# A change to a kernel

A Trainium2 kernel in Tile for eight cores. Each change is traced through the code before it is run; then its result is given, and at the end why.

## The inputs

From the reference program:

~~~python
kernel_name = 'mk_seq_preln_d1_jaxref_r8_c0f5d7'
_drawn_inputs = setup_float32
def setup_float32(seed: int=0):
    np.random.seed(seed)
    _w = jnp.asarray
    def _L0_attn_setup():
        import jax, jax.numpy as jnp
        import numpy as np
        EPS = 1e-08
        def log_g(x):
            return jnp.where(x >= 0, jnp.log(jax.nn.relu(x) + 0.5 + EPS), -jax.nn.softplus(-x) + EPS)
        key = jax.random.key(0)
        k_x, k_w = jax.random.split(key)
        B, S, D, H = (8, 512, 128, 128)
        x_t = jax.random.normal(k_x, (B, S, D), dtype=jnp.float32)
        std = np.sqrt(2.0 / (5.0 * (3 * H)))
        W = jax.random.normal(k_w, (3 * H, D), dtype=jnp.float32) * std
        return {'x_t': x_t, 'W': W}
    _L0_attn_in = _L0_attn_setup()
    def _L0_ffn_setup():
        import jax, jax.numpy as jnp
        import numpy as np
        B, S, D, E, F = (2, 256, 128, 8, 512)
        key = jax.random.key(0)
        k1, k2, k3, k4 = jax.random.split(key, 4)
        x = jax.random.normal(k1, (B, S, D), dtype=jnp.float32)
        gate_w = jax.random.normal(k2, (E, D), dtype=jnp.float32) * 0.02
        w1 = jax.random.normal(k3, (E, D, F), dtype=jnp.float32) * 0.02
        w2 = jax.random.normal(k4, (E, F, D), dtype=jnp.float32) * 0.02
        return {'x': x, 'gate_w': gate_w, 'w1': w1, 'w2': w2}
    _L0_ffn_in = _L0_ffn_setup()
    _d = {'L0_attn_x_t': _L0_attn_in['x_t'], 'L0_attn_W': _L0_attn_in['W'], 'L0_ffn_gate_w': _L0_ffn_in['gate_w'], 'L0_ffn_w1': _L0_ffn_in['w1'], 'L0_ffn_w2': _L0_ffn_in['w2']}
    _x0 = _d['L0_attn_x_t']
    _d['L0_attn_x_t'] = jax.random.normal(jax.random.fold_in(jax.random.key(0), 1), (16, 256, 128), dtype=_x0.dtype)
    del _x0
    return _d
def setup_float32(seed=0):
    import zlib
    import numpy as np
    out = dict(_drawn_inputs(seed))
    spreads = {}
    factors = {}
    for name, (base, spread) in spreads.items():
        noise = np.random.default_rng([zlib.crc32(name.encode()), seed]).standard_normal(out[name].shape)
        drawn = base * np.exp(spread * noise) if base else spread * noise
        out[name] = jnp.asarray(drawn.astype(out[name].dtype))
    for name, factor in factors.items():
        out[name] = (out[name] * factor).astype(out[name].dtype)
    return out
def setup_inputs():
    return {k: jnp.asarray(v).astype(jnp.bfloat16) for k, v in setup_float32(0).items()}
~~~

## The kernel

This version passes the check below.

~~~python
import concourse.bass as bass
from concourse import mybir
from concourse.libnrt import PhysicalAddress
from concourse.replica_groups import get_dma_mask_from_physical, logical_to_physical_core_id
AF = mybir.ActivationFunctionType
OP = mybir.AluOpType
AX = mybir.AxisListType
BF = mybir.dt.bfloat16
F16 = mybir.dt.float16
F32 = mybir.dt.float32
U32 = mybir.dt.uint32
I32 = mybir.dt.int32
ET = mybir.EngineType
B, S, D, E, F = 16, 256, 128, 8, 512
T = 4
C = 64
NS = E * C
NX = D + E + 1
LN_EPS = 1e-05
EPS = 1e-08
def mask_to_root(arm, r):
    base = arm.logical - arm.logical % 8
    node = arm.node_id_4
    return get_dma_mask_from_physical(logical_to_physical_core_id(base + r, node), logical_to_physical_core_id(base, node))
def input_shard_spec():
    return {"L0_attn_x_t": (("core_a", "core_b", "hbm"), None, None)}
def kernel(tc, ins, outs):
    nc = tc.nc
    out = outs[0]
    x_in = ins["L0_attn_x_t"]
    w_in = ins["L0_attn_W"]
    gw_in = ins["L0_ffn_gate_w"]
    w1_in = ins["L0_ffn_w1"]
    w2_in = ins["L0_ffn_w2"]
    with (
        tc.sbuf_pool(name="const", bufs=1) as cp,
        tc.sbuf_pool(name="work", bufs=4) as wp,
        tc.tile_pool(name="psa", bufs=3, space=bass.MemoryType.PSUM) as psa,
        tc.tile_pool(name="psb", bufs=2, space=bass.MemoryType.PSUM) as psb,
        tc.tile_pool(name="psr", bufs=1, space=bass.MemoryType.PSUM) as psr,
        tc.tile_pool(name="psx", bufs=2, space=bass.MemoryType.PSUM) as psx,
    ):
        x = cp.tile([128, 2, 2, D], BF, name="x")
        w = cp.tile([128, 3, D], BF, name="w")
        gw = cp.tile([E, D], BF, name="gw")
        xv = x_in[:, :, :].rearrange("b (p j) d -> b p j d", j=2)
        nc.sync.dma_start(out=x[:, 0], in_=xv[0])
        nc.scalar.dma_start(out=x[:, 1], in_=xv[1])
        nc.sync.dma_start(out=w[:], in_=w_in[:, :].rearrange("(c p) d -> p c d", p=128))
        nc.scalar.dma_start(out=gw[:], in_=gw_in[:, :])
        w1 = cp.tile([128, E, F], BF, name="w1")
        w2 = cp.tile([128, E, 4, D], BF, name="w2")
        for e in range(0, E, 4):
            nc.sync.dma_start(out=w1[:, e : e + 4], in_=w1_in[e : e + 4, :, :].rearrange("e d f -> d e f"))
            nc.sync.dma_start(out=w2[:, e : e + 4], in_=w2_in[e : e + 4, :, :].rearrange("e (p c) d -> p e c d", c=4))
        eps = cp.tile([128, 1], F32, name="eps")
        mhalf = cp.tile([128, 1], F32, name="mhalf")
        onesb = cp.tile([128, 128], BF, name="onesb")
        ident = cp.tile([128, 128], BF, name="ident")
        identh = cp.tile([128, 128], F16, name="identh")
        aug = cp.tile([128, 2, NX], F32, name="aug")
        tri = cp.tile([128, 128], BF, name="tri")
        iota8 = cp.tile([128, 2, E], F32, name="iota8")
        base = cp.tile([1, 2, E], BF, name="base")
        iotas = cp.tile([128, NS], F16, name="iotas")
        iotap = cp.tile([128, 4], F32, name="iotap")
        every = [cp.tile([128, 8, 2, D], BF, name=f"every{b}") for b in range(2)]
        nc.vector.memset(onesb[:], 1.0)
        nc.vector.memset(eps[:], LN_EPS)
        nc.vector.memset(mhalf[:], -0.5)
        for i in range(2):
            nc.vector.memset(aug[:, i, D + E : NX], (-1.0 if i == 0 else 1.0) / D)
        nc.gpsimd.affine_select(out=ident[:], in_=onesb[:], compare_op=OP.is_equal, fill=0.0, base=0,
                                pattern=[[-1, 128]], channel_multiplier=1)
        nc.gpsimd.affine_select(out=tri[:], in_=onesb[:], compare_op=OP.is_gt, fill=0.0, base=0,
                                pattern=[[1, 128]], channel_multiplier=-1)
        nc.gpsimd.iota(iota8[:], pattern=[[0, 2], [1, E]], base=0, channel_multiplier=0, allow_small_or_imprecise_dtypes=True)
        nc.gpsimd.iota(base[:], pattern=[[0, 2], [C, E]], base=0, channel_multiplier=0, allow_small_or_imprecise_dtypes=True)
        nc.gpsimd.iota(iotas[:], pattern=[[1, NS]], base=0, channel_multiplier=0, allow_small_or_imprecise_dtypes=True)
        nc.gpsimd.iota(iotap[:], pattern=[[2 * C, 4]], base=0, channel_multiplier=1, allow_small_or_imprecise_dtypes=True)
        for b in range(2):
            nc.gpsimd.memset(every[b][:].bitcast(F32), 0.0)
        nc.gpsimd.tensor_copy(aug[:, 0, 0:D], ident[:])
        nc.gpsimd.tensor_copy(identh[:], ident[:])
        wT = cp.tile([128, 3, 128], BF, name="wT")
        st = cp.tile([128, 4, 6], F32, name="st")
        mv = cp.tile([128, 4, 2], F32, name="mv")
        sd = cp.tile([128, 4], F32, name="sd")
        rs = cp.tile([128, 4], F32, name="rs")
        xn = cp.tile([128, 4, D], BF, name="xn")
        xnT = [cp.tile([128, S], BF, name=f"xnT{b}") for b in range(2)]
        sp = [cp.tile([128, 2, S], F32, name=f"sp{b}") for b in range(2)]
        dd = [cp.tile([128, S], F32, name=f"d{b}") for b in range(2)]
        gsum = cp.tile([E, 1], F32, name="gsum")
        gm = cp.tile([E, 1], F32, name="gm")
        gwc = cp.tile([E, D], F32, name="gwc")
        xr = cp.tile([128, 4, 128], F32, name="xr")
        fg = [cp.tile([128, S], F32, name=f"fg{b}") for b in range(2)]
        sh = [cp.tile([128, S], F32, name=f"sh{b}") for b in range(2)]
        gg = [cp.tile([128, S], F32, name=f"gg{b}") for b in range(2)]
        v = [cp.tile([128, S], F32, name=f"v{b}") for b in range(2)]
        hT = [cp.tile([128, S], F32, name=f"hT{b}") for b in range(2)]
        res = [cp.tile([128, 2, D], BF, name=f"res{b}") for b in range(2)]
        m8 = [cp.tile([128, 2, 8], F32, name=f"m8{b}") for b in range(2)]
        i8 = [cp.tile([128, 2, 8], U32, name=f"i8{b}") for b in range(2)]
        mask = [cp.tile([128, 2, E], BF, name=f"mask{b}") for b in range(2)]
        prod = [cp.tile([128, 2, E], F32, name=f"prod{b}") for b in range(2)]
        slot = [cp.tile([128, 2], F32, name=f"slot{b}") for b in range(2)]
        slot16 = [cp.tile([128, 2], F16, name=f"slot16{b}") for b in range(2)]
        nm = [cp.tile([128, 2], F32, name=f"nm{b}") for b in range(2)]
        st2 = [[cp.tile([128, 6], F32, name=f"st2{b}{j}") for j in range(2)] for b in range(2)]
        va = [[cp.tile([128, 2], F32, name=f"va{b}{j}") for j in range(2)] for b in range(2)]
        vs = [[cp.tile([128, 1], F32, name=f"vs{b}{j}") for j in range(2)] for b in range(2)]
        rs2 = [[cp.tile([128, 1], F32, name=f"rs2{b}{j}") for j in range(2)] for b in range(2)]
        xc = [cp.tile([128, 2, D], BF, name=f"xc{b}") for b in range(2)]
        P = [cp.tile([128, 2, NS], BF, name=f"P{b}") for b in range(2)]
        xs = [[cp.tile([128, NS // n], BF, name=f"xs{b}{i}") for i in range(n)] for b, n in ((0, 2), (1, 1))]
        srow = [cp.tile([128, S], F16, name=f"srow{b}") for b in range(2)]
        PT = [[cp.tile([128, S], BF, name=f"PT{b}{q}") for q in range(4)] for b in range(2)]
        warm = cp.tile([128, 1], F32, name="warm")
        def stats(b):
            for j in range(2):
                nc.vector.bn_stats(st[:, 2 * b + j], x[:, b, j])
        def spread(b):
            for j in range(2):
                nc.vector.bn_aggr(mv[:, 2 * b + j], st[:, 2 * b + j])
            bs = slice(2 * b, 2 * b + 2)
            nc.scalar.activation(sd[:, bs], mv[:, bs, 1], AF.Sqrt, bias=eps[:])
        def inverse(b):
            bs = slice(2 * b, 2 * b + 2)
            nc.vector.reciprocal(rs[:, bs], sd[:, bs])
        def normed(b, j, eng, pn):
            t = 2 * b + j
            eng.tensor_scalar(xn[:, t], x[:, b, j], mv[:, t, 0:1], rs[:, t : t + 1], op0=OP.subtract, op1=OP.mult)
            nc.tensor.transpose(pn[:, j], xn[:, t], ident[:])
        def gates(b, pn):
            nc.vector.tensor_copy(xnT[b][:].rearrange("d (p j) -> d j p", j=2), pn[:])
            g = psa.tile([128, 2, S], F32, tag="pa", name="gfi")
            for c in range(2):
                nc.tensor.matmul(g[:, c], lhsT=wT[:, c], rhs=xnT[b][:], start=True, stop=True)
            nc.scalar.activation(sp[b][:], g[:], AF.Softplus, scale=-1.0)
        def drive(b, gh):
            nc.vector.scalar_tensor_tensor(gg[b][:], gh[b][:], 0.5 + EPS, sh[b][:], op0=OP.add, op1=OP.max)
        def weigh(b, eng):
            eng.scalar_tensor_tensor(v[b][:], fg[b][:], 1.0, gg[b][:], op0=OP.subtract, op1=OP.mult)
        def scan(b):
            nc.vector.tensor_tensor_scan(hT[b][:], fg[b][:], v[b][:], 0.0, op0=OP.mult, op1=OP.add)
        def add_state(b):
            for j in range(2):
                hj = hT[b][:].rearrange("d (p j) -> d j p", j=2)[:, j]
                nc.tensor.matmul(x1[b][:, j], lhsT=hj, rhs=aug[:, 1], start=False, stop=j == 1)
        def peak(b):
            for j in range(2):
                nc.vector.max(m8[b][:, j], x1[b][:, j, D : D + E])
        def moments(b, j):
            nc.vector.bn_stats(st2[b][j][:], x1[b][:, j, 0:D])
        def choose(b):
            for j in range(2):
                nc.vector.max_index(i8[b][:, j], m8[b][:, j], x1[b][:, j, D : D + E])
        def variance(b, j):
            nc.vector.bn_aggr(va[b][j][:], st2[b][j][:])
        def rstd(b, j):
            nc.vector.tensor_scalar(vs[b][j][:], va[b][j][:, 1:2], LN_EPS, None, op0=OP.add)
            nc.gpsimd.tensor_tensor(rs2[b][j][:], vs[b][j][:], mhalf[:], op=OP.pow)
        def onehot(b):
            nc.vector.tensor_tensor(mask[b][:], iota8[:], i8[b][:, :, 0:1].to_broadcast([128, 2, E]), op=OP.is_equal)
        t = {}
        def rank(b):
            rk = t["rk", b] = psr.tile([128, 2, E], F32, tag="pr", name="rk")
            nc.tensor.matmul(rk[:], lhsT=onesb[0:1, :], rhs=base[:], start=True, stop=False)
            nc.tensor.matmul(rk[:, 0], lhsT=tri[:], rhs=mask[b][:, 0], start=False, stop=False)
            nc.tensor.matmul(rk[:, 1], lhsT=onesb[:], rhs=mask[b][:, 0], start=False, stop=False)
            nc.tensor.matmul(rk[:, 1], lhsT=tri[:], rhs=mask[b][:, 1], start=False, stop=True)
        def centre(b):
            nc.scalar.copy(nm[b][:], x1[b][:, :, D + E])
            for j in range(2):
                nc.scalar.activation(xc[b][:, j], x1[b][:, j, 0:D], AF.Identity, bias=nm[b][:, j : j + 1])
        def pick(b):
            nc.vector.tensor_tensor(prod[b][:], mask[b][:], t["rk", b][:], op=OP.mult)
        def place(b):
            nc.vector.tensor_reduce(slot[b][:], prod[b][:], axis=AX.X, op=OP.add)
        def place16(b):
            nc.vector.tensor_copy(slot16[b][:], slot[b][:])
        def spread_slots(b):
            psl = t["psl", b] = psr.tile([128, 2, 128], F32, tag="pr", name="psl")
            for j in range(2):
                nc.tensor.matmul(psl[:, j], lhsT=slot16[b][:, j : j + 1].to_broadcast([128, 128]), rhs=identh[:], start=True, stop=True)
        def slotrow(b):
            nc.scalar.copy(srow[b][:], t["psl", b][:].rearrange("p t q -> p (t q)"))
        def sortmat(b, j):
            nc.vector.tensor_scalar(P[b][:, j], iotas[:], slot[b][:, j : j + 1], rs2[b][j][:], op0=OP.is_equal, op1=OP.mult)
        def gather(b, j):
            k = len(xs[b])
            n = NS // k
            for i in range(k):
                if j == 0:
                    t["xs", b, i] = psa.tile([128, n], F32, tag="pa", name="pxs")
            for i in range(k):
                nc.tensor.matmul(t["xs", b, i][:], lhsT=xc[b][:, j], rhs=P[b][:, j, i * n : (i + 1) * n], start=j == 0, stop=j == 1)
        def sorted_rows(b, i, eng):
            if eng is nc.scalar:
                eng.copy(xs[b][i][:], t["xs", b, i][:])
            else:
                eng.tensor_copy(xs[b][i][:], t["xs", b, i][:])
        def unsortmat(b, q):
            nc.vector.tensor_scalar(PT[b][q][:], srow[b][:], iotap[:, q : q + 1], None, op0=OP.is_equal)
        def up(b, q):
            h = t["h", b, q] = psa.tile([128, 2, 4, C], F32, tag="pa", name="h")
            for k in range(2):
                e = 2 * q + k
                n = E // len(xs[b])
                for c in range(4):
                    nc.tensor.matmul(h[:, k, c], lhsT=w1[:, e, c::4], rhs=xs[b][e // n][:, (e % n) * C : (e % n + 1) * C],
                                     start=True, stop=True)
        def act(b, q):
            g = t["g", b, q] = wp.tile([128, 2, 4, C], BF, name="g")
            nc.scalar.activation(g[:], t["h", b, q][:], AF.Gelu)
        def down(b, q):
            o = t["o", b, q] = psb.tile([128, D], F32, tag="pb", name="o")
            for c in range(4):
                for k in range(2):
                    nc.tensor.matmul(o[k * C : (k + 1) * C], lhsT=t["g", b, q][:, k, c], rhs=w2[:, 2 * q + k, c], start=c == 0, stop=c == 3)
        def outb(b, q):
            ob = t["ob", b, q] = wp.tile([128, D], BF, name="ob")
            nc.vector.tensor_copy(ob[:], t["o", b, q][:])
        def back(b, q):
            for j in range(2):
                nc.tensor.matmul(x1[b][:, j, 0:D], lhsT=PT[b][q][:, j * 128 : (j + 1) * 128], rhs=t["ob", b, q][:],
                                 start=False, stop=q == 3 and j == 1, skip_group_check=True)
        def result(b, eng):
            if eng is nc.scalar:
                eng.copy(res[b][:], x1[b][:, :, 0:D])
            else:
                eng.tensor_copy(res[b][:], x1[b][:, :, 0:D])
        def busy(n, pool=psb, tag="pb"):
            pb = pool.tile([128, 512], F32, tag=tag, name="busy")
            for _ in range(n):
                nc.tensor.matmul(pb[:], lhsT=ident[:], rhs=x[:].rearrange("p b j d -> p (b j d)"), start=True, stop=True)
        with tc.manual_schedule(engines={ET.PE, ET.Activation, ET.DVE}):
            pxr = psx.tile([128, 4, 128], BF, tag="px", name="pxr")
            for b in range(2):
                for j in range(2):
                    nc.tensor.transpose(pxr[:, 2 * b + j], x[:, b, j], ident[:])
            pw = psr.tile([128, 3, 128], BF, tag="pr", name="pw")
            for c in range(3):
                nc.tensor.transpose(pw[:, c], w[:, c], ident[:])
            pn = [psb.tile([128, 2, 128], BF, tag="pb", name="pn") for b in range(2)]
            stats(0)
            spread(0)
            stats(1)
            nc.scalar.copy(xr[:], pxr[:])
            inverse(0)
            spread(1)
            nc.scalar.copy(wT[:], pw[:])
            normed(0, 0, nc.vector, pn[0])
            normed(0, 1, nc.vector, pn[0])
            inverse(1)
            normed(1, 0, nc.vector, pn[1])
            normed(1, 1, nc.vector, pn[1])
            gates(0, pn[0])
            gates(1, pn[1])
            nc.vector.tensor_reduce(gsum[:], gw[:], axis=AX.X, op=OP.add)
            nc.vector.tensor_scalar(gm[:], gsum[:], 1.0 / D, None, op0=OP.mult)
            nc.vector.tensor_scalar(gwc[:], gw[:], gm[:], None, op0=OP.subtract)
            gh = [psb.tile([128, S], F32, tag="pb", name="gh") for b in range(2)]
            for b in range(2):
                nc.tensor.matmul(gh[b][:], lhsT=wT[:, 2], rhs=xnT[b][:], start=True, stop=True)
            pg = psr.tile([128, E], F32, tag="pr", name="pg")
            nc.tensor.transpose(pg[:], gwc[:], aug[0:E, 0, 0:E])
            busy(1, psa, "pa")
            nc.vector.tensor_copy(aug[:, 0, D : D + E], pg[:])
            nc.vector.tensor_scalar(aug[:, 1, 0 : D + E], aug[:, 0, 0 : D + E], -1.0, None, op0=OP.mult)
            for b in range(2):
                nc.vector.tensor_tensor(dd[b][:], sp[b][:, 0], sp[b][:, 1], op=OP.subtract)
            x1 = []
            for b in range(2):
                xl = psx.tile([128, 2, NX], F32, tag="px", name="x1")
                for j in range(2):
                    nc.tensor.matmul(xl[:, j], lhsT=xr[:, 2 * b + j], rhs=aug[:, 0], start=j == 0, stop=False)
                x1.append(xl)
            for b in range(2):
                nc.scalar.activation(sh[b][:], gh[b][:], AF.Sigmoid)
            for b in range(2):
                nc.scalar.activation(fg[b][:], dd[b][:], AF.Sigmoid, scale=-1.0)
            nc.scalar.activation(warm[:], eps[:], AF.Gelu)
            drive(0, gh)
            drive(1, gh)
            weigh(0, nc.vector)
            weigh(1, nc.vector)
            scan(0)
            scan(1)
            busy(2, psa, "pa")
            add_state(0)
            add_state(1)
            plan = [
                (19.90, peak, 0), (20.06, moments, 0, 0), (20.26, choose, 0), (20.41, variance, 0, 0), (20.49, moments, 0, 1),
                (20.68, onehot, 0), (20.77, rstd, 0, 0), (20.84, variance, 0, 1), (20.91, peak, 1), (21.06, rstd, 0, 1),
                (21.13, moments, 1, 0), (21.33, choose, 1), (21.48, pick, 0), (21.56, onehot, 1), (21.70, place, 0),
                (21.78, moments, 1, 1), (21.98, sortmat, 0, 0), (22.30, sortmat, 0, 1), (22.63, place16, 0),
                (22.70, variance, 1, 0), (22.78, variance, 1, 1), (22.85, pick, 1), (22.94, rstd, 1, 0), (23.00, rstd, 1, 1),
                (23.08, place, 1), (23.28, place16, 1), (23.70, sortmat, 1, 0), (24.02, unsortmat, 0, 0), (24.20, sortmat, 1, 1),
                (24.53, unsortmat, 0, 1), (24.73, unsortmat, 0, 2), (24.92, unsortmat, 0, 3), (25.16, sorted_rows, 1, 0, nc.vector),
                (25.83, outb, 0, 0), (26.10, outb, 0, 1), (26.30, unsortmat, 1, 0), (26.50, unsortmat, 1, 1), (26.70, unsortmat, 1, 2),
                (26.90, unsortmat, 1, 3), (27.40, outb, 0, 2), (27.70, outb, 0, 3), (28.60, result, 0, nc.vector),
                (28.95, outb, 1, 0), (29.20, outb, 1, 1), (29.60, outb, 1, 2), (29.80, outb, 1, 3), (30.50, result, 1, nc.scalar),
                (20.80, centre, 0), (22.10, centre, 1), (23.10, sorted_rows, 0, 0, nc.scalar), (23.37, sorted_rows, 0, 1, nc.scalar),
                (23.64, slotrow, 0), (24.00, act, 0, 0), (24.48, act, 0, 1), (24.96, act, 0, 2), (25.45, act, 0, 3),
                (25.93, slotrow, 1), (26.47, act, 1, 0), (26.95, act, 1, 1), (28.07, act, 1, 2), (28.55, act, 1, 3),
                (19.95, busy, 1), (20.97, rank, 0), (21.30, busy, 2), (21.85, rank, 1), (22.40, gather, 0, 0), (22.78, gather, 0, 1),
                (23.04, spread_slots, 0), (23.17, busy, 1), (23.50, up, 0, 0), (23.77, up, 0, 1), (24.03, up, 0, 2), (24.30, spread_slots, 1),
                (24.43, gather, 1, 0), (24.70, gather, 1, 1), (25.00, up, 0, 3), (25.37, down, 0, 0), (25.63, down, 0, 1),
                (26.00, up, 1, 0), (26.30, back, 0, 0), (26.43, up, 1, 1), (26.70, back, 0, 1), (26.94, down, 0, 2), (27.20, down, 0, 3),
                (27.60, up, 1, 2), (27.87, up, 1, 3), (28.10, back, 0, 2), (28.25, back, 0, 3), (28.50, down, 1, 0), (28.75, down, 1, 1),
                (29.03, down, 1, 2), (29.30, down, 1, 3), (29.70, back, 1, 0), (29.80, back, 1, 1), (29.90, back, 1, 2), (30.10, back, 1, 3),
            ]
            for _, stage, *args in sorted(plan, key=lambda p: p[0]):
                stage(*args)
        with tc.collective(replica_groups=[list(range(8))], shared_outs=[every[0][:], every[1][:]], sems=2) as cc:
            sems = cc.sems
            for arm in tc.SwitchCoreId([ET.Pool], n=256):
                me = arm.logical % 8
                if me == 0:
                    total = 0
                    for r in range(1, 8):
                        total += bin(mask_to_root(arm, r)).count("1")
                    cc.wait_entry_barrier(synchronizes=[every[0][:], every[1][:]])
                    for b in range(2):
                        cc.wait_inc(sems[b], total, acquire=[every[b][:]])
                else:
                    root = PhysicalAddress.from_phys(logical_to_physical_core_id(arm.logical - me, arm.node_id_4), node_id=arm.node_id_4)
                    for b in range(2):
                        cc.remote_dma(every[b][:, me], res[b][:], remote_sem=sems[b], pid=root.pnc, routing_id=root.rid,
                                      dma_engine_mask=mask_to_root(arm, me))
        ov = out[:, :, :].rearrange("(r b) (p j) d -> b p r j d", r=8, j=2)
        for b in range(2):
            eng = nc.sync if b == 0 else nc.scalar
            eng.dma_start(out=ov[b][:, 0], in_=res[b][:])
            eng.dma_start(out=ov[b][:, 1:4], in_=every[b][:, 1:4])
            eng.dma_start(out=ov[b][:, 4:8], in_=every[b][:, 4:8])
~~~

## The check

Each version is built for the chip and then run in the instruction-level simulator with its race detector on. The run must end, and the outputs must be finite and agree with the reference within bounds. A version can fail by a data race, a semaphore race, a deadlock, NaN or inf, wrong values, a read of memory that it has not written, or a refusal by the build. The simulator fills memory that was never written with NaN and refuses most reads of bytes that still belong to an earlier tile. Tile gives a tile its slot at its first write; tiles of one tag take their slots in the order in which the code first writes them, while other ready work may be reordered; a deadlock over slots is found when the kernel is built.

## Change 1, to the kernel above

~~~diff
--- before.py
+++ after.py
@@ -117,6 +117,7 @@
         xs = [[cp.tile([128, NS // n], BF, name=f"xs{b}{i}") for i in range(n)] for b, n in ((0, 2), (1, 1))]
         srow = [cp.tile([128, S], F16, name=f"srow{b}") for b in range(2)]
         PT = [[cp.tile([128, S], BF, name=f"PT{b}{q}") for q in range(4)] for b in range(2)]
+        most = cp.tile([1, 1], I32, name="most")
         warm = cp.tile([128, 1], F32, name="warm")
         def stats(b):
             for j in range(2):
@@ -232,6 +233,44 @@
                 eng.copy(res[b][:], x1[b][:, :, 0:D])
             else:
                 eng.tensor_copy(res[b][:], x1[b][:, :, 0:D])
+        def census():
+            pc = t["pc"] = psr.tile([1, 2, E], F32, tag="pr", name="pc")
+            for b in range(2):
+                for j in range(2):
+                    nc.tensor.matmul(pc[:, b], lhsT=onesb[:, 0:1], rhs=mask[b][:, j], start=b + j == 0, stop=b + j == 2)
+        def largest():
+            nc.vector.tensor_reduce(most[:], t["pc"][:].rearrange("p b e -> p (b e)"), axis=AX.X, op=OP.max)
+        def every_expert():
+            xa = cp.tile([128, 4, D], BF, name="xa")
+            xaT = cp.tile([128, 4, 128], BF, name="xaT")
+            mf = cp.tile([128, 4, E], F32, name="mf")
+            acc = cp.tile([128, 4, D], F32, name="acc")
+            for b in range(2):
+                for j in range(2):
+                    u = 2 * b + j
+                    nc.tensor.matmul(x1[b][:, j], lhsT=xr[:, u], rhs=aug[:, 0], start=j == 0, stop=False)
+                add_state(b)
+                nc.vector.tensor_copy(acc[:, 2 * b : 2 * b + 2], x1[b][:, :, 0:D])
+                nc.vector.tensor_copy(mf[:, 2 * b : 2 * b + 2], mask[b][:])
+                for j in range(2):
+                    u = 2 * b + j
+                    nc.vector.tensor_scalar(xa[:, u], xc[b][:, j], rs2[b][j][:], None, op0=OP.mult)
+                    pa = psb.tile([128, 128], BF, tag="pb", name="pa")
+                    nc.tensor.transpose(pa[:], xa[:, u], ident[:])
+                    nc.vector.tensor_copy(xaT[:, u], pa[:])
+            for e in range(E):
+                ga = wp.tile([128, 4, 4, 128], BF, name="ga")
+                for c in range(4):
+                    ha = psa.tile([128, 4, 128], F32, tag="pa", name="ha")
+                    nc.tensor.matmul(ha[:], lhsT=w1[:, e, c::4], rhs=xaT[:], start=True, stop=True)
+                    nc.scalar.activation(ga[:, c], ha[:], AF.Gelu)
+                for u in range(4):
+                    oa = psb.tile([128, D], F32, tag="pb", name="oa")
+                    for c in range(4):
+                        nc.tensor.matmul(oa[:], lhsT=ga[:, c, u], rhs=w2[:, e, c], start=c == 0, stop=c == 3)
+                    nc.vector.scalar_tensor_tensor(acc[:, u], oa[:], mf[:, u, e : e + 1], acc[:, u], op0=OP.mult, op1=OP.add)
+            for b in range(2):
+                nc.vector.tensor_copy(x1[b][:, :, 0:D], acc[:, 2 * b : 2 * b + 2])
         def busy(n, pool=psb, tag="pb"):
             pb = pool.tile([128, 512], F32, tag=tag, name="busy")
             for _ in range(n):
@@ -301,13 +340,13 @@
                 (23.08, place, 1), (23.28, place16, 1), (23.70, sortmat, 1, 0), (24.02, unsortmat, 0, 0), (24.20, sortmat, 1, 1),
                 (24.53, unsortmat, 0, 1), (24.73, unsortmat, 0, 2), (24.92, unsortmat, 0, 3), (25.16, sorted_rows, 1, 0, nc.vector),
                 (25.83, outb, 0, 0), (26.10, outb, 0, 1), (26.30, unsortmat, 1, 0), (26.50, unsortmat, 1, 1), (26.70, unsortmat, 1, 2),
-                (26.90, unsortmat, 1, 3), (27.40, outb, 0, 2), (27.70, outb, 0, 3), (28.60, result, 0, nc.vector),
-                (28.95, outb, 1, 0), (29.20, outb, 1, 1), (29.60, outb, 1, 2), (29.80, outb, 1, 3), (30.50, result, 1, nc.scalar),
+                (26.90, unsortmat, 1, 3), (27.40, outb, 0, 2), (27.70, outb, 0, 3), (25.75, largest),
+                (28.95, outb, 1, 0), (29.20, outb, 1, 1), (29.60, outb, 1, 2), (29.80, outb, 1, 3),
                 (20.80, centre, 0), (22.10, centre, 1), (23.10, sorted_rows, 0, 0, nc.scalar), (23.37, sorted_rows, 0, 1, nc.scalar),
                 (23.64, slotrow, 0), (24.00, act, 0, 0), (24.48, act, 0, 1), (24.96, act, 0, 2), (25.45, act, 0, 3),
                 (25.93, slotrow, 1), (26.47, act, 1, 0), (26.95, act, 1, 1), (28.07, act, 1, 2), (28.55, act, 1, 3),
                 (19.95, busy, 1), (20.97, rank, 0), (21.30, busy, 2), (21.85, rank, 1), (22.40, gather, 0, 0), (22.78, gather, 0, 1),
-                (23.04, spread_slots, 0), (23.17, busy, 1), (23.50, up, 0, 0), (23.77, up, 0, 1), (24.03, up, 0, 2), (24.30, spread_slots, 1),
+                (23.04, spread_slots, 0), (23.17, busy, 1), (23.50, up, 0, 0), (23.77, up, 0, 1), (24.03, up, 0, 2), (24.30, spread_slots, 1), (24.55, census),
                 (24.43, gather, 1, 0), (24.70, gather, 1, 1), (25.00, up, 0, 3), (25.37, down, 0, 0), (25.63, down, 0, 1),
                 (26.00, up, 1, 0), (26.30, back, 0, 0), (26.43, up, 1, 1), (26.70, back, 0, 1), (26.94, down, 0, 2), (27.20, down, 0, 3),
                 (27.60, up, 1, 2), (27.87, up, 1, 3), (28.10, back, 0, 2), (28.25, back, 0, 3), (28.50, down, 1, 0), (28.75, down, 1, 1),
@@ -315,6 +354,11 @@
             ]
             for _, stage, *args in sorted(plan, key=lambda p: p[0]):
                 stage(*args)
+            n = nc.values_load(most[0:1, 0:1], engines=[ET.PE, ET.Activation, ET.DVE], min_val=0, max_val=S)
+            with tc.If(n > 0, preferred_fallthrough_block=False):
+                every_expert()
+            result(0, nc.vector)
+            result(1, nc.scalar)
         with tc.collective(replica_groups=[list(range(8))], shared_outs=[every[0][:], every[1][:]], sems=2) as cc:
             sems = cc.sems
             for arm in tc.SwitchCoreId([ET.Pool], n=256):
~~~

### Trace

1. The diff, hunk by hunk.
   - Hunk 1 adds `most`, a [1,1] I32 SBUF tile.
   - Hunk 2 adds `census` (a new PSUM tile `pc` in `psr`, tag "pr"; PE reads `onesb` and `mask`), `largest` (DVE, `pc` to `most`) and `every_expert` (tiles `xa`, `xaT`, `mf`, `acc`, `ga`; PSUM tiles `pa`, `oa` on tag "pb" and `ha` on tag "pa"; it rewrites `x1`).
   - Hunk 3 takes both `result` calls out of the plan and adds `(25.75, largest)`.
   - Hunk 3 also adds `(24.55, census)` to the PE line of the plan.
   - Hunk 4 loads `n` from `most`, opens `tc.If(n > 0)` around `every_expert()`, then calls both `result`s.

2. `most`. Its only writer is `nc.vector.tensor_reduce(most[:], ...)` and its reader is `values_load(most[0:1, 0:1], ...)`, later in program order under the same name. The input is [1,16] F32 in PSUM and the output is a 4-byte SBUF element, so VectorE may do it. This closes.

3. `census` operands. lhsT is `onesb[:, 0:1]` (K=128, M=1) and rhs is `mask[b][:, j]` [128,8] BF. The output `pc[:, b]` is 8 F32 on partition 0. Trips: (0,0) start=True; (0,1) and (1,0) no flag at start; (1,1) stop since b+j==2. Does `pc[:, 1]` accumulate on stale data, having no start of its own? The Trainium skill's PSUM page states that a first matmul clears the bits over the whole 2 KiB bank in the quadrant, so (1,0) overwrites and (1,1) adds. `mask[1]` comes from `onehot` at 21.56. The values are sound.

4. `census` slot. Pool `psr` has `bufs=1`, so tag "pr" has one slot. Pool banks are psa 3, psb 2, psr 1, psx 2, a total of 8, the whole PSUM, so no spare bank exists. Who holds the slot at 24.55? The tiles of "pr" in write order:
   - `pw`, then `pg`, copied out before the plan begins.
   - `rk` for b=0, written at 20.97, last read by `pick` at 21.48.
   - `rk` for b=1, written at 21.85, last read at 22.85.
   - `psl` for b=0, written at 23.04, read by `slotrow` at 23.64.
   - `psl` for b=1, written at 24.30, read by `(25.93, slotrow, 1)`.
   - `pc`, first written at 24.55.
   
   In each earlier handover the last read stands ahead of the next first write: 21.48 before 21.85, 22.85 before 23.04, 23.64 before 24.30. For `pc` it is reversed: the slot comes free only after 25.93.

5. Can the wait for `slotrow(1)` end? `slotrow` is `nc.scalar.copy(srow[b][:], t["psl", b][:]...)`, on Activation. The block is `tc.manual_schedule(engines={ET.PE, ET.Activation, ET.DVE})`, and the plan is issued by `sorted(plan, key=lambda p: p[0])`. On Activation the entries ahead of 25.93 include `act` at 24.00, 24.48, 24.96 and `(25.45, act, 0, 3)`. The Trainium skill's TensorE page gives ScalarE strict FIFO order, so the copy runs only after `act(0, 3)`. That activation reads `t["h", 0, 3]`, written by `(25.00, up, 0, 3)` on PE.

6. PE order around the new entry: `spread_slots(1)` 24.30, `gather(1,0)` 24.43, `census` 24.55, `gather(1,1)` 24.70, `up(0,3)` 25.00. The TensorE page says matmuls start and complete in program order; only LDWEIGHTS is pulled ahead. So `up(0,3)` cannot pass `census` in the queue. The ring is: `census` needs the slot of `psl` b=1; that needs `slotrow(1)`; that sits behind `act(0,3)`; that needs `up(0,3)`; that sits behind `census`.

7. Could reordering when the kernel is built undo the ring? PE and Activation are both listed in `manual_schedule`, whose point is that the written order of those engines is kept. Moving `up(0,3)` ahead of `census`, or `slotrow(1)` ahead of `act(0,3)`, would be a departure from that order on a listed engine. No other engine takes part in the ring. Could tile order be swapped so that `pc` precedes `psl` b=1? Tiles of one tag are first written in code order, and `psl` b=1 is already written at 24.30. The ring stays.

8. `largest` at 25.75 on DVE waits on `census` too, which holds `outb(0,0)` at 25.83 behind it. That is a further consequence of the same ring, not a separate one.

9. `every_expert`, x1. The first matmul, `start=j == 0`, clears the bank; [128,2,137] F32 is 1096 bytes, within 2 KiB. The j=1 matmul overwrites, and `add_state` adds from `hT` and `aug[:, 1]`, both still held. `acc` then takes the residual. `back` into `x1` came earlier on PE and is replaced in full. This is consistent.

10. Dense experts. `xa` is `xc` times `rs2`, whose writes precede `sortmat`. `pa` is [128,128] BF from a BF input, legal for a transpose. `ha` [128,4,128] F32 is exactly 2048 bytes, one bank. e=0, c=0 uses `w1[:, 0, 0::4]`, features 4p, matching `w2` row 4p+c; e=3 and e=7 differ only in the index. Each u runs four matmuls over c into `oa` and is read before its slot is retaken two tiles on. The pointer scalar `mf[:, u, e:e+1]` is F32. One PSUM input goes to each DVE operation. Nothing fails here.

11. Space. `ga` is 4096 bytes at four slots, 16 KiB; `xa`, `xaT`, `mf` and `acc` add about 4 KiB. Growth is small against some 208 KiB.

12. The condition. The 512 tokens give a positive maximum, so the branch would run, and both `result`s follow in program order ahead of the output DMAs. This would give the expected values if it were reached.

13. Weighing. The slot ring of steps 4 to 7 rests on the written order of two manually scheduled engines and does not depend on timing or data. It is met while the kernel is built, ahead of any value. The remaining doubt is whether the scheduler might let later work on a listed engine pass a blocked instruction. The forecast is a deadlock over the single "pr" slot at `census`.

Verdict before the run: it deadlocks (chance of passing: 6 in 100).

### Result

The version deadlocked.

~~~text
concourse.bass_interp.DeadlockException: Deadlock detected!
Tile pc_423 (needed by I-424, InstMatmult from kernel.py::240) is waiting for a slot of tag 'pr' of pool 'psr' (bufs=1); all of that tag's slots are held by psl_415.
If the tiles on a line above must be live at the same time, raise bufs= for their tag or give some of them another tag.
Core 0, ins I-425, InstMatmult from kernel.py::240 deadlocked waiting for instruction I-424, InstMatmult from kernel.py::240 to start in instruction I-425
Core 0, ins I-426, InstMatmult from kernel.py::240 deadlocked waiting for instruction I-425, InstMatmult from kernel.py::240 to start in instruction I-426
Core 0, ins I-428, InstMatmult from kernel.py::200 deadlocked waiting for instruction I-427, InstMatmult from kernel.py::240 to start in instruction I-428
Core 0, ins I-434, InstMatmult from kernel.py::214 deadlocked waiting for instruction I-428, InstMatmult from kernel.py::200 to start in instruction I-434
Core 0, ins I-435, InstMatmult from kernel.py::214 deadlocked waiting for instruction I-434, InstMatmult from kernel.py::214 to start in instruction I-435
Core 0, ins I-436, InstMatmult from kernel.py::214 deadlocked waiting for instruction I-434, InstMatmult from kernel.py::214 to start in instruction I-436
Core 0, ins I-437, InstMatmult from kernel.py::214 deadlocked waiting for instruction I-436, InstMatmult from kernels/tile_own_4
~~~

## Trying a fix

Steps 4 to 6 found this fault: `pc_423`, needed by I-424 at line 240, waits for the only `pr` slot, held by `psl_415`. `census` can be moved behind `up(0, 3)` and `slotrow(1)`; 26.05 does that, and `largest` follows it at 26.20. The message is cut at its end.

~~~diff
--- before.py
+++ after.py
@@ -341,5 +341,5 @@
                 (24.53, unsortmat, 0, 1), (24.73, unsortmat, 0, 2), (24.92, unsortmat, 0, 3), (25.16, sorted_rows, 1, 0, nc.vector),
                 (25.83, outb, 0, 0), (26.10, outb, 0, 1), (26.30, unsortmat, 1, 0), (26.50, unsortmat, 1, 1), (26.70, unsortmat, 1, 2),
-                (26.90, unsortmat, 1, 3), (27.40, outb, 0, 2), (27.70, outb, 0, 3), (25.75, largest),
+                (26.90, unsortmat, 1, 3), (27.40, outb, 0, 2), (27.70, outb, 0, 3), (26.20, largest),
                 (28.95, outb, 1, 0), (29.20, outb, 1, 1), (29.60, outb, 1, 2), (29.80, outb, 1, 3),
                 (20.80, centre, 0), (22.10, centre, 1), (23.10, sorted_rows, 0, 0, nc.scalar), (23.37, sorted_rows, 0, 1, nc.scalar),
@@ -347,5 +347,5 @@
                 (25.93, slotrow, 1), (26.47, act, 1, 0), (26.95, act, 1, 1), (28.07, act, 1, 2), (28.55, act, 1, 3),
                 (19.95, busy, 1), (20.97, rank, 0), (21.30, busy, 2), (21.85, rank, 1), (22.40, gather, 0, 0), (22.78, gather, 0, 1),
-                (23.04, spread_slots, 0), (23.17, busy, 1), (23.50, up, 0, 0), (23.77, up, 0, 1), (24.03, up, 0, 2), (24.30, spread_slots, 1), (24.55, census),
+                (23.04, spread_slots, 0), (23.17, busy, 1), (23.50, up, 0, 0), (23.77, up, 0, 1), (24.03, up, 0, 2), (24.30, spread_slots, 1), (26.05, census),
                 (24.43, gather, 1, 0), (24.70, gather, 1, 1), (25.00, up, 0, 3), (25.37, down, 0, 0), (25.63, down, 0, 1),
                 (26.00, up, 1, 0), (26.30, back, 0, 0), (26.43, up, 1, 1), (26.70, back, 0, 1), (26.94, down, 0, 2), (27.20, down, 0, 3),
~~~

`up(0, 3)` at 25.00 no longer stands behind `census`, so `act(0, 3)` and `slotrow(1)` can finish and free the slot. No later tile takes `pr`. `largest` at 26.20 follows the only matmuls it needs, and `census` needs nothing later on DVE. No space is added. The remaining risk is the branch, which has not yet run: its control flow, its new tiles or its rewritten `x1` could show a second fault. Chance of passing: 82 in 100.

The patched version passed the check.

The pass confirms that `census` at 26.05 and `largest` at 26.20 close no ring, and that the version with its branch gives values within bounds in the simulator; it was not run on a chip. The patch cures the fault for the check and keeps the whole change. PE work from `back(0, 0)` on now waits behind `slotrow(1)`. Any PE place after `up(0, 3)` avoids the ring of step 6, if `largest` follows `census`. The plan time of `census` need not be later than that of `slotrow(1)`, which runs on another engine; only the write itself has to wait for it.

## Why change 1 failed

The rule, from the message and the code: a tile in a one-slot tag cannot be written until the previous tile's last reader has run, so that reader must not depend on work queued behind the write. Before the change, `psl` for b=1 was the last tile of tag "pr". Nothing on PE needed its slot again, so the slot set no bound on how late `slotrow(1)` could come in the Activation order.

On a chip. The build stops while the instructions are being ordered, so no program exists and nothing reaches a chip.

The trace in hindsight. The forecast was right. Steps 4 to 6 decided it: the "pr" holder list, `slotrow(1)` behind `act(0,3)`, and `up(0,3)` behind `census`. In step 10, "One PSUM input goes to each DVE operation" should read at most one, since the writes of `mf` and `xa` take none. The reversed plan times in step 4 would not suffice alone, because a reader on another engine may have a later time and still run while PE waits. The ring of steps 5 and 6 is what decides. Step 7 guessed what `manual_schedule` keeps, since its definition is not printed; the message settles PE's order and the doubt left in step 13. The dense path in steps 9 to 12 also stands in the patched version, so that version's pass supports it. The trace named no second fault.

To carry over. When a change adds a tile to a one-slot tag in a manually ordered plan, find the last reader of the tile before it and follow back that reader's engine queue and what each entry in it waits for. If this reaches work placed behind the new write, the slot never comes free.
